# A change to a kernel

A Trainium2 kernel in Tile. Each change is traced through the code before it is run; then its result is given, and at the end why.

## The reference

~~~python
import numpy as np
import jax
import jax.numpy as jnp
def _softmax(x, axis=-1):
    return jax.nn.softmax(x, axis=axis)
def _gelu(x):
    return jax.nn.gelu(x, approximate=True)
def _silu(x):
    return jax.nn.silu(x)
def _sigmoid(x):
    return jax.nn.sigmoid(x)
def _layernorm(x, axis=-1, eps=1e-5):
    m = jnp.mean(x, axis=axis, keepdims=True)
    v = jnp.var(x, axis=axis, keepdims=True)
    return (x - m) / jnp.sqrt(v + eps)
def _scatter_add(tgt, idx, src, axis=0):
    return tgt.at[idx].add(src)
def _segment_sum(src, seg, n):
    return jax.ops.segment_sum(src, seg, n)
kernel_name = 'mk_adj_resnorm_d1_adj_64_67bb22'
def setup_inputs(seed: int = 0):
    np.random.seed(seed)
    _w = jnp.asarray
    def _rec_inputs():
        import jax
        import jax.numpy as jnp
        _gk = jax.random.key(seed)
        x = -0.000929 + 1 * jax.random.normal(jax.random.fold_in(_gk, 1), (8, 2048, 64), jnp.float32)
        _w = (1.0 + jnp.arange(2048, dtype=jnp.float32)) ** -0.5
        _w = _w / _w.mean()
        _pij = jnp.clip(0.00390625 * _w[:, None] * _w[None, :], 0.0, 1.0)
        _a = jax.random.uniform(jax.random.fold_in(_gk, 2), (2048, 2048)) < _pij
        adj = _a.astype(jnp.int32)
        return x, adj
    x, adj = _rec_inputs()
    def _L0_gnn_setup():
        import jax, jax.numpy as jnp
        import numpy as np
        NEG = -1e+16
        LN_EPS = 1e-05
        def _gat_layer(h, mask, b):
            scores = jnp.einsum('...nd,...md->...nm', h, h)
            scores = jnp.where(mask, scores, NEG)
            attn = jax.nn.softmax(scores, axis=-1)
            return jnp.einsum('...nm,...md->...nd', attn, h) + b
        key = jax.random.key(seed)
        ks = jax.random.split(key, 6)
        B, N, C, H, D = (8, 2048, 64, 4, 64)
        x = jax.random.normal(ks[0], (B, N, C), dtype=jnp.float32)
        graph = jax.random.randint(ks[1], (N, N), 0, 2, dtype=jnp.int32)
        bnd_h = float(np.sqrt(6.0 / (C + D)))
        Wh = jax.random.uniform(ks[2], (H, D, C), jnp.float32, -bnd_h, bnd_h)
        bh = jnp.zeros((H, D), jnp.float32)
        bnd_o = float(np.sqrt(6.0 / (H * D + D)))
        Wo = jax.random.uniform(ks[3], (D, H * D), jnp.float32, -bnd_o, bnd_o)
        bo = jnp.zeros((D,), jnp.float32)
        gamma = jnp.ones((D,), jnp.float32)
        beta = jnp.zeros((D,), jnp.float32)
        return {'x': x, 'graph': graph, 'Wh': Wh, 'bh': bh, 'Wo': Wo, 'bo': bo, 'gamma': gamma, 'beta': beta}
    _L0_gnn_all = _L0_gnn_setup()
    _L0_gnn_in = {k: v for k, v in _L0_gnn_all.items() if k in ('Wh', 'bh', 'Wo', 'bo', 'gamma', 'beta', )}
    del _L0_gnn_all
    return {
        "x": x,
        "adj": adj,
        "L0_gnn_Wh": _L0_gnn_in["Wh"],
        "L0_gnn_bh": _L0_gnn_in["bh"],
        "L0_gnn_Wo": _L0_gnn_in["Wo"],
        "L0_gnn_bo": _L0_gnn_in["bo"],
        "L0_gnn_gamma": _L0_gnn_in["gamma"],
        "L0_gnn_beta": _L0_gnn_in["beta"],
    }
def reference(x, adj, L0_gnn_Wh, L0_gnn_bh, L0_gnn_Wo, L0_gnn_bo, L0_gnn_gamma, L0_gnn_beta):
    import jax
    import jax.numpy as jnp
    def _L0_gnn_ref(x, graph, Wh, bh, Wo, bo, gamma, beta):
        import jax, jax.numpy as jnp
        import numpy as np
        NEG = -1e+16
        LN_EPS = 1e-05
        def _gat_layer(h, mask, b):
            scores = jnp.einsum('...nd,...md->...nm', h, h)
            scores = jnp.where(mask, scores, NEG)
            attn = jax.nn.softmax(scores, axis=-1)
            return jnp.einsum('...nm,...md->...nd', attn, h) + b
        B, N, C = x.shape
        H, D, _ = Wh.shape
        mask = graph + jnp.eye(N, dtype=graph.dtype) > 0
        h = jnp.einsum('bnc,hdc->bhnd', x, Wh)
        out_h = _gat_layer(h, mask[None, None], bh[None, :, None, :])
        cat = jnp.transpose(out_h, (0, 2, 1, 3)).reshape(B, N, H * D)
        z = jax.nn.leaky_relu(cat, negative_slope=0.2)
        h2 = jnp.einsum('bnk,dk->bnd', z, Wo)
        out2 = _gat_layer(h2, mask[None], bo)
        z2 = jax.nn.leaky_relu(out2, negative_slope=0.2)
        mu = jnp.mean(z2, axis=-1, keepdims=True)
        var = jnp.mean(jnp.square(z2 - mu), axis=-1, keepdims=True)
        out = (z2 - mu) * jax.lax.rsqrt(var + LN_EPS) * gamma + beta
        return out
    x = _layernorm(x + _L0_gnn_ref(x, adj, L0_gnn_Wh, L0_gnn_bh, L0_gnn_Wo, L0_gnn_bo, L0_gnn_gamma, L0_gnn_beta), axis=-1)
    return x
~~~

## The kernel

This version passes the check below. Parts that the changes do not touch are left out, as marked.

~~~python
from contextlib import ExitStack
import math
import concourse.bass as bass
import concourse.tile as tile
from concourse import mybir
from concourse.masks import make_identity
from concourse._compat import with_exitstack
F32 = mybir.dt.float32
I32 = mybir.dt.int32
BF16 = mybir.dt.bfloat16
U8 = mybir.dt.uint8
U16 = mybir.dt.uint16
# ... lines 13 to 28 left out
def general_kernel(ctx: ExitStack, tc: tile.TileContext, x, adj, Wh, bh, Wo, bo, gamma, beta, out):
    nc = tc.nc
    B, N, C = x.shape
    H, D, _ = Wh.shape
    P = 128
    NB = N // P
    GI = 2
    GR = GI * P
    NG = NB // GI
    HP = H // 2
    HALF = N // 2
    const = ctx.enter_context(tc.tile_pool(name="const", bufs=1))
    big = ctx.enter_context(tc.tile_pool(name="big", bufs=1))
    epool = ctx.enter_context(tc.tile_pool(name="epool", bufs=4 * GI))
    work = ctx.enter_context(tc.tile_pool(name="work", bufs=1))
    small = ctx.enter_context(tc.tile_pool(name="small", bufs=8))
    psum = ctx.enter_context(tc.tile_pool(name="psum", bufs=2, space=bass.MemoryType.PSUM))
# ... lines 46 to 49 left out
    turn = [0]
    def evacuate(dst, src):
        turn[0] += 1
        if turn[0] % 2:
            nc.scalar.copy(dst, src)
# ... lines 55 to 99 left out
    hNs = [big.tile([P, NB, 3, D], F32, name=f"hN{k}") for k in range(2)]
    h2N = big.tile([P, NB, 3, D], F32, name="h2N")
# ... lines 102 to 112 left out
    class Unit:
# ... lines 114 to 117 left out
        def prepare(self):
# ... lines 119 to 123 left out
            n, rows = self.n, slice(self.b2 * C, (self.b2 + 1) * C)
            w = whT[rows, self.hp * P:(self.hp + 1) * P]
            xt = xT[self.bp]
            self.hT = big.tile([P, N], F32, tag="hT", name=f"hT{n}")
            for c in range(N // 512):
                p = bank(f"ph{n}_{c}")
                nc.tensor.matmul(p, w, xt[rows, c * 512:(c + 1) * 512], start=True, stop=True)
                evacuate(self.hT[:, c * 512:(c + 1) * 512], p)
            self.hN = hNs[n % 2]
            for c in range(NB // 4):
                p = bank(f"pn{n}_{c}")
                for k in range(4):
                    m = 4 * c + k
                    nc.tensor.matmul(p[:, k * P:(k + 1) * P], xt[rows, m * P:(m + 1) * P], w,
# ... lines 138 to 141 left out
        def scores(self, g, step):
# ... lines 143 to 152 left out
            for c in range(HALF // 512):
                for j in range(2):
                    rows = slice(j * D, (j + 1) * D)
                    c0 = half * HALF + c * 512
                    nc.tensor.matmul(ps[j][:, c * 512:(c + 1) * 512], self.hT[rows, r * P:(r + 1) * P],
                                     self.hT[rows, c0:c0 + 512], start=True, stop=True)
# ... lines 159 to 167 left out
        def values(self, g, between):
            n = self.n
            O = [psum.tile([P, GR], F32, tag=f"o{j}", name=f"o{n}_{g}_{j}", bufs=1) for j in range(2)]
            def turned(m):
# ... lines 172 to 176 left out
                t = work.tile([P, 512], F32, tag="et", name=f"et{n}_{g}_{m}", bufs=2)
                if m % 8 in (1, 4, 7):
                    nc.vector.tensor_copy(t, p)
                else:
                    nc.scalar.copy(t, p)
                return t
            t = None
            for m in range(NB):
# ... lines 185 to 188 left out
                ahead = turned(m + 1) if m + 1 < NB else None
                for j in range(2):
                    nc.tensor.matmul(O[j], self.hN[:, m, j:j + 2, :].rearrange("p a d -> p (a d)"),
                                     t[:, j * GR:(j + 1) * GR], start=(m == 0), stop=(m == NB - 1))
# ... lines 193 to 197 left out
            rz = work.tile([P, GR], F32, tag="rz", name=f"rz{n}_{g}")
            z = work.tile([P, GR], F32, tag="z", name=f"z{n}_{g}")
# ... lines 200 to 207 left out
        def project(self, g, z):
            p = bank(f"pp{self.n}_{g}")
            w = woT[:, self.hp, :]
            rows = slice(self.b2 * D, (self.b2 + 1) * D)
            nc.tensor.matmul(p[rows, :GR], w, z, start=True, stop=True)
# ... lines 213 to 215 left out
            hT = h2T[rows, g * GR:(g + 1) * GR]
            hN = h2N[:, g * GI:(g + 1) * GI, 2 * self.b2, :]
            pn = p[:, GR:GR + GI * D].rearrange("p (i d) -> p i d", i=GI)
            if self.hp == 0:
                nc.vector.tensor_copy(hT, p[rows, :GR])
                nc.vector.tensor_copy(hN, pn)
            else:
                nc.vector.tensor_add(hT, hT, p[rows, :GR])
                nc.vector.tensor_add(hN, hN, pn)
        def finish(self, g, z):
# ... lines 226 to 231 left out
            rows = p.rearrange("p (s k d) -> p s k d", s=2, d=D)
            y = work.tile([P, K, D], F32, tag="y", name=f"y{n}_{g}", bufs=2)
            def norm(src, tag):
                st = small.tile([P, 4, K], F32, tag="st", name=f"st{n}_{g}_{tag}", bufs=2)
                sq = work.tile([P, K, D], F32, tag="rz", name=f"sq{n}_{g}_{tag}")
# ... lines 237 to 244 left out
            norm(rows[:, 0], 0)
            nc.vector.tensor_mul(y, y, gam.unsqueeze(1).to_broadcast([P, K, D]))
            nc.vector.tensor_add(y, y, bet.unsqueeze(1).to_broadcast([P, K, D]))
            nc.vector.tensor_add(y, y, rows[:, 1])
# ... lines 249 to 260 left out
    todo = [(u, g) for u in units for g in range(NG)]
# ... lines 262 to 264 left out
    for k, (u, g) in enumerate(todo):
# ... lines 266 to 277 left out
        if u.second and u.bp + 1 < B // 2:
            if g == NG - 5:
                xst = load_x(u.bp + 1)
            if g == NG - 3:
# ... lines 282 to 292 left out
def fast_kernel(ctx: ExitStack, tc: tile.TileContext, x, adj, Wh, bh, Wo, bo, gamma, beta, out, flag):
    nc = tc.nc
    B, N, C = x.shape
    H, D, _ = Wh.shape
    P = 128
    NB = N // P
# ... lines 299 to 302 left out
    ROW = Q * PW
    PO = 2 * (D + 1)
    NS = (N - BASE) // SET
    NG = (NS + 1) // 2
    M = SET * H
    GM = 2 * Q * SET
# ... lines 309 to 314 left out
    assert NS * SET == N - BASE and HUB % 4 == 0 and BASE <= HUB <= 64 and NS % S10 == 0 and (NS - ROT) % S10 == 0
# ... lines 316 to 331 left out
    const = ctx.enter_context(tc.tile_pool(name="const", bufs=1))
    dram = ctx.enter_context(tc.tile_pool(name="scratch", bufs=1, space=bass.MemoryType.DRAM))
    stage = ExitStack()
    early = stage.enter_context(tc.tile_pool(name="early", bufs=1))
    ROWS = 10
    rowp = stage.enter_context(tc.tile_pool(name="rowp", bufs=ROWS))
    work = stage.enter_context(tc.tile_pool(name="work", bufs=2))
    begin = ExitStack()
    psum = begin.enter_context(tc.tile_pool(name="psum", bufs=2, space=bass.MemoryType.PSUM))
    def two(name, tag="s", **kw):
        return psum.tile([P, 2, 512], F32, tag=tag, name=name, **kw)
    def half(k):
        return slice(k * 64, (k + 1) * 64)
    def rows_tile(name):
        return rowp.tile([P, Q, PW], F32, tag="rows", name=name)
# ... lines 347 to 363 left out
    table1 = dram.tile([N, ROW], F32, name="table1")
    table2 = dram.tile([N, ROW], F32, name="table2")
    NV = (NS + 7) // 8
    rall = const.tile([P, NG + 2, 8], F32, name="rall")
# ... lines 368 to 374 left out
    maskh = const.tile([P, NB, HUB * H], U8, name="maskh")
# ... lines 376 to 383 left out
    def start_x(i):
        t = xrow[i] = rows_tile(f"x{i}")
# ... lines 386 to 388 left out
        runs = list(spans(i * P, P))
# ... lines 390 to 395 left out
    def save_x(i):
        nc.sync.dma_start(out=table1[i * P:(i + 1) * P, :], in_=xrow[i].rearrange("n q c -> n (q c)"))
# ... lines 398 to 421 left out
    held = {}
# ... lines 423 to 425 left out
    def make_powers():
# ... lines 427 to 432 left out
        count = held["count"] = work.tile([P, 2, 512], F32, tag="xTg", name="count", bufs=3).rearrange("p a b -> p (a b)").bitcast(I32)
# ... lines 434 to 439 left out
    def make_numbers():
        n = HALFN // (SEG // 2)
        count = held.pop("count")
# ... lines 443 to 448 left out
    def weights():
        pw = two("pw")
# ... lines 451 to 458 left out
        for r in range(2):
            nc.scalar.copy(whT[half(r), :], pw[half(r), r, H * D:])
    def more_weights():
        po = two("po")
# ... lines 463 to 465 left out
    def turn(tp, rows):
        for q in range(Q):
            nc.tensor.transpose(tp[:, q * P:(q + 1) * P], rows[:, q, 1:1 + P], ident)
    def leaky(cat, n, name):
        z = work.tile([P, HP, 2, n], F32, tag="z", name=name, bufs=3)
# ... lines 471 to 497 left out
    def hub_mask():
        pm = two("pm")
        for m in range(NB):
# ... lines 501 to 511 left out
    def hub_by_sets(c):
        k = slice(c * SET // 4, (c + 1) * SET // 4)
        nc.scalar.copy(hubs.rearrange("n (s k) -> n s k", k=SET)[:, :, k],
                       hubm[:, BASE:].rearrange("n (k s) -> n s k", s=NS)[:, :, k])
    def hub_mask_sets():
        pm = [two(f"pms{k}") for k in range(2)]
# ... lines 518 to 528 left out
    def hub_columns():
        py = two("pyh")
# ... lines 531 to 536 left out
    def turn_x(i):
        tp = two(f"px{i}")
        turn(tp[:, 0, :], xrow[i])
        nc.scalar.copy(xT[:, :, i * P:(i + 1) * P], tp[:, 0, :].rearrange("c (q n) -> c q n", q=Q))
    def hub_scores(i, t, lower=False):
        sp = two(f"sh{i}_{t}")
# ... lines 543 to 561 left out
    def hub_values(i, t):
        for v in range(2):
            for k in range(2):
                for p in range(2):
                    for u in range(2):
                        c0 = (2 * p + k) * HW + (2 * v + u) * HV
                        nc.tensor.matmul(hubo[t][half(u), v, k * PO + p * K1:k * PO + (p + 1) * K1], es[t][:, c0:c0 + 64],
                                         xrow[i][:, 2 * t + k, sums(p)], start=(i == 0 and k == 0 and p == 0),
                                         stop=(i == NB - 1), skip_group_check=True)
    def hub_end(t):
        op = hubo[t][:, :, :2 * PO].rearrange("a v (k c) -> a v k c", k=2)
        r = rall[:, NG + t, :].rearrange("a (v k p) -> a v k p", v=2, k=2)
# ... lines 574 to 579 left out
    def hub_later(t, new):
        n = 2 * HUB
        osb = hub_osb[t]
        def turn_back():
# ... lines 584 to 587 left out
            ot = held["oth", t] = work.tile([P, H, n], F32, tag="ot", name=f"otbh{t}")
            nc.scalar.copy(ot.rearrange("c h (w n) -> c h w n", w=8),
                           pt.rearrange("c (w n) -> c w n", w=8)[:, :, :HV].rearrange("c w (n h) -> c h w n", h=H))
        def through_heads():
            cat = new(f"cath{t}", "C")
            project(held.pop(("oth", t)), cat, n)
            z = held["zh", t] = leaky(cat, n, f"zh{t}")
            leak(z)
        def to_table():
            z = held.pop(("zh", t))
# ... lines 598 to 616 left out
    def load_adj(r, t, m):
# ... lines 618 to 630 left out
        if m == 1:
# ... lines 632 to 634 left out
            for h in range(2):
# ... lines 636 to 643 left out
                assert c + w <= NS
# ... lines 645 to 652 left out
    def keep_keys(dst, pk):
        w = HALFN // (SEG // 2)
        nc.scalar.copy(dst.rearrange("p (j q) -> p j q", q=w), pk.rearrange("p b c -> p (b c)").rearrange("p (q j) -> p j q", q=w))
# ... lines 656 to 671 left out
    def pick(r):
# ... lines 673 to 675 left out
        def top(src, dst, last):
            def job():
# ... lines 678 to 680 left out
            return job
# ... lines 682 to 695 left out
        runs = [(64 * k, s0 + w_r * k, min(w_r, n_r - w_r * k)) for k in range((n_r + w_r - 1) // w_r)]
        def slots():
            nc.vector.tensor_copy(over[:, 2 * r + 1:2 * r + 2], best[:, P - 1:P])
            pb = two(f"pb{r}")[:, 0, :] if r == 0 else bank[0]
# ... lines 700 to 702 left out
            t = work.tile([P, 14, SET], I32, tag="member", name=f"spare{r}").rearrange("p s k -> p (s k)")
# ... lines 704 to 706 left out
        slots.turns = True
        todo.append(slots)
        def members(a, b):
            def job():
                w = b - a
                t = work.tile([P, 14, SET], I32, tag="member", name=f"member{a}")
# ... lines 713 to 717 left out
            return job
# ... lines 719 to 722 left out
    rows = {}
# ... lines 724 to 729 left out
    def gather(table, s, layer, new):
        t = rows[layer, s] = new(f"g{layer}_{s}")
        if layer == 1:
            s = set0(s // 2) + s % 2
        bound = {} if layer == 2 and place(s) < RING else dict(bounds_check=N - 1, oob_is_err=False)
        nc.gpsimd.indirect_dma_start(out=t.rearrange("n q c -> n (q c)"), out_offset=None, in_=table,
                                     in_offset=bass.IndirectOffsetOnAxis(ap=index[:, s:s + 1], axis=0), **bound)
    def own_rows(m):
        s0, w = quad(m)
        t = held["x", m] = work.tile([P, 2 * GM], F32, tag="xo", name=f"xo{m}", bufs=2)
        src = xT[:, :, BASE:].rearrange("c q (k s) -> c s q k", s=NS)[:, s0:s0 + w]
        nc.gpsimd.tensor_copy(t[:, :w * Q * SET].rearrange("c (s q k) -> c s q k", s=w, q=Q), src)
    def columns(g, cat):
        n = quad(g // 2)[1] * Q * SET
        for k in range(2):
            nc.tensor.matmul(cat[:, k, :n], gram[:, g % 2 * 2 + k, :], held["x", g // 2][:, :n], start=True, stop=True)
    def keep_columns(g, cat):
        n = quad(g // 2)[1] * Q * SET
        if g % 2 == 0:
            held["y", g // 2] = work.tile([P, 2 * GM, H], F32, tag="yg", name=f"y{g // 2}", bufs=2)
        nc.scalar.copy(held["y", g // 2][:, :n, g % 2 * 2:g % 2 * 2 + 2], cat[:, :, :n].rearrange("p a n -> p n a"))
    def scores(g, sp):
        xt = held.pop(("T", 1, g)).rearrange("c j (q n) -> c j q n", q=Q)
        y = held["y", g // 2][:, g % 2 * GM:(g % 2 + 1) * GM, :].rearrange("p n h -> p (n h)")
# ... lines 754 to 770 left out
    def values(g, op):
        e = es[g % 2]
        rw = [rows.pop((1, 2 * g + j)) for j in range(2)]
# ... lines 774 to 779 left out
    def invert(g, op):
        v = op.rearrange("a j (k c) -> a (j k) c", k=2)[:, :, :2 * (D + 2)].rearrange("a w (s c) -> a w s c", s=2)
        osb = held["o", g] = work.tile([P, 4, 2, D], F32, tag="osb", name=f"osb{g}")
# ... lines 783 to 788 left out
    def turn_values(g, op):
        osb = held.pop(("o", g))
        for w in range(4):
            nc.tensor.transpose(turned(op)[:, w, :], osb[:RC, w].rearrange("a s c -> a (s c)"), ident[:RC, :RC])
    def keep_values(g, op):
        ot = held["ot", g] = work.tile([P, H, GM], F32, tag="ot", name=f"otb{g}")
        v = turned(op)
        for p in range(2):
            nc.scalar.copy(ot.rearrange("c h (p w n) -> c p h w n", p=2, w=4)[:, p],
                           v[:, :, p * 64:p * 64 + M].rearrange("c w (n h) -> c h w n", h=H))
    def second_maps(g, ph):
        z = held.pop(("z", g))
        for hp in range(HP):
            for p in range(2):
                src = z[:, hp, :, p * 4 * SET:(p + 1) * 4 * SET].rearrange("k s (w n) -> k s w n", w=4)
                dst = ph[half(p), :].rearrange("k (w s n) -> k s w n", w=4, s=2)
                nc.tensor.matmul(dst, woT[:, hp, :], src, start=(hp == 0), stop=(hp == HP - 1))
    def keep_own(g, ph):
        t = held["own", g] = work.tile([P, GM], F32, tag="own", name=f"own{g}")
        nc.vector.tensor_copy(t, ph)
        nc.gpsimd.tensor_copy(own[:, :, set0(g) * SET:(set0(g) + 2) * SET].rearrange("c q (j n) -> c j q n", j=2),
                              t.rearrange("c (j q n) -> c j q n", j=2, q=Q))
    def second_rows(g, pr):
        nc.tensor.transpose(pr, held.pop(("own", g)), ident)
    def keep_rows(g, pr):
        r = rowts[g % 4]
        nc.vector.tensor_tensor(r[:GM, 1:1 + P], pr, bob[:GM].rearrange("n p d -> n (p d)"), OP.add)
        dst = table2[BASE:, :].rearrange("(n s) (q c) -> s q n c", s=NS, q=Q)
        for j in range(2):
            (nc.scalar if j and g >= NG - 2 else nc.sync).dma_start(out=dst[set0(g) + j], in_=r[j * Q * SET:(j + 1) * Q * SET])
    xbs = [early.tile([P, 8, D], F32, name="xb"), share[5][:, :8 * D].rearrange("p (b d) -> p b d", b=8)]
    table3 = dram.tile([NV + 1, P, 8 * D], F32, name="table3")
    def nodes(v, ap, tile):
        four = tile.rearrange("(t n) b d -> n t b d", n=32)
        for a in range(2):
            s = 8 * v + 4 * a
            w = min(4, NS - s)
            if w <= 0:
                continue
            for t in range(4):
                p0 = t * 32 + a * SET
                rest = ap[2 * (t % 2) + t // 2::4, BASE:, :].rearrange("f (k s) c -> k f s c", s=NS)[1:, :, s:s + w, :]
                yield (tile[p0 + 1:p0 + SET].rearrange("p (f w) c -> p f (w c)", f=2)[:, :, :w * D],
                       rest.rearrange("k f s c -> k f (s c)"))
            for s1, node, n in firsts(s, w):
                for t in range(2):
                    k0 = s1 - s
                    yield (four[a * SET][2 * t:2 * t + 2].rearrange("u (f w) c -> u f (w c)", f=2)[:, :, k0 * D:(k0 + n) * D],
                           ap.rearrange("(f u v) n c -> v u f (n c)", f=2, u=2)[t, :, :, node * D:(node + n) * D])
    def load_own(v):
        t = xbs[v % len(xbs)]
        if v == NV:
            for p in range(2):
                nc.sync.dma_start(out=t[p * 64:p * 64 + HUB, :Q], in_=x[p::2, :HUB, :].rearrange("q n c -> n q c"))
            return
        for dst, src in nodes(v, x, t):
            nc.sync.dma_start(out=dst, in_=src)
    def add_beta(v):
        t = xbs[v % len(xbs)]
        nc.vector.tensor_tensor(t, t, bet.unsqueeze(1).to_broadcast([P, 8, D]), OP.add)
        nc.sync.dma_start(out=table3[v], in_=t.rearrange("p b d -> p (b d)"))
    todo = {}
    def more(n):
        for _ in range(n):
            if pieces:
                load_adj(*pieces.pop(0))
    make_powers()
    nc.gpsimd.memset(over, 0.0)
    nc.gpsimd.memset(cand, 0.0)
    make_lows()
    more(2)
    turn_x(0)
    weights()
    hub_links()
    hub_columns()
    load_x(2)
    load_x(3)
    picks = []
    def some(n):
        for _ in range(n):
            if picks:
                picks.pop(0)()
    def turns():
        return bool(picks) and getattr(picks[0], "turns", False)
    for e in es:
# ... lines 874 to 888 stand in the diff
            load_parameters()
            nc.gpsimd.memset(rall[:, NG:, :], 1.0)
            nc.gpsimd.memset(rall2, 1.0)
            for k in range(SET):
                nc.gpsimd.memset(bits[:, k:k + 1], N << k)
            nc.gpsimd.memset(shifts[:, 2:3], EPS)
            nc.gpsimd.memset(ones, 1.0)
            for t in rowts + xbs[:1]:
                nc.gpsimd.memset(t, 1.0)
        for t in range(2):
            hub_scores(i, t, i == 0 or i > 13 or i > 4 and t == 1)
            if t == 0 and i + 1 < NB:
                turn_x(i + 1)
            if pend:
                hub_values(*pend)
            pend = i, t
            if t == 1 and i == 0:
                hub_mask()
                more_weights()
                make_numbers()
            if t == 1 and i in (2, 4):
# ... lines 910 to 924 stand in the diff
        keep_columns(g, cat)
    hub_values(*pend)
    assert saved == NB
    rest = [job for job in picks if getattr(job, "later", False)]
# ... lines 929 to 944 stand in the diff
    def one(name, tag):
        return psum1.tile([P, 2, 512], F32, tag=tag, name=name)
    def late_two(name):
        return one(name, "S")
    NU = (NS + 3) // 4
    sets = [[NS - 1]] + [list(range(4 * u, 4 * u + 4)) for u in range(NU - 1)]
    assert NS % 8 == 1
    def side(u):
        return (u - 1) % 2 if u else 0
    bd = [t.rearrange("p (k q n) -> p k q n", k=4, q=Q) for t in (share[2][:, :512], share[2][:, 512:], share[4])]
    es2 = [t.rearrange("p (b k n) -> p b k n", b=2 * Q, k=4) for t in share[:2]]
    esh = [share[5][:, k * 488:(k + 1) * 488] for k in range(2)]
    ownb = share[3][:, :Q * 2 * HUB].rearrange("c (q p n) -> c q p n", q=Q, p=2)
    linked = maskh[:, 1:10, :].rearrange("p m n -> p (m n)")[:, :NS * SET].rearrange("p (s k) -> p s k", k=SET)
    def spread_own(u):
        w = len(sets[u])
        for p in range(2):
            src = own[half(p), :, sets[u][0] * SET:(sets[u][0] + w) * SET]
            nc.scalar.copy(bd[u % 3][half(p), :w, :, 16 * p:16 * p + SET], src.rearrange("c q (k n) -> c k q n", k=w))
    def clear_own():
        nc.vector.memset(ownb, 0.0)
        for p in range(2):
            nc.vector.tensor_copy(ownb[half(p), :, p, :], ownh[half(p)].rearrange("c t (k n) -> c (t k) n", k=2))
    def clear_ends():
        nc.vector.memset(es2[0][:, :, :, 2 * SET:], 1.0)
        nc.vector.memset(es2[0][:, :, :1, SET:2 * SET], 1.0)
    def link():
        for k in (slice(0, RING - 1), slice(NS - 1, NS)):
            nc.vector.tensor_scalar(index[:, k], index[:, k], N - 1, None, OP.bitwise_and)
        nc.vector.tensor_scalar(linked, mask.rearrange("p s (k h) -> p s k h", h=H)[:, :, :, 0], 0.0, None, OP.is_equal)
    W2 = D + 2
    hub_order = [NHB] + list(range(NHB))
    oh2 = bank[1]
    def hub_block(k, t):
        b = hub_order[k]
        rows["h", k] = t
        n = BASE if b == NHB else hub_sets(b)[1] * SET
        s0 = b * S10
        src = table2[:BASE, :] if b == NHB else table2[BASE:, :].rearrange("(k s) c -> s k c", s=NS)[s0:s0 + n // SET]
        nc.sync.dma_start(out=t.rearrange("n q c -> n (q c)")[:n], in_=src)
    def hub_scores2(k, sp):
        b = hub_order[k]
        n = BASE if b == NHB else hub_sets(b)[1] * SET
        held["sh", k] = sp
        for q in range(Q):
            if b == NHB:
                keys = ownh[:, q // 2, q % 2 * HUB:q % 2 * HUB + n]
            else:
                keys = own[:, q, b * S10 * SET:b * S10 * SET + n]
            nc.tensor.matmul(sp[:n, q * 2 * HUB:(q + 1) * 2 * HUB], keys, ownb[:, q, :, :].rearrange("c p n -> c (p n)"),
                             start=True, stop=True)
    def hub_lift2(k):
        b = hub_order[k]
        n = BASE if b == NHB else hub_sets(b)[1] * SET
        sp = held.pop(("sh", k))
        e = esh[k % 2]
        m = maskh[:n, 0, :].rearrange("p (k h) -> p k h", h=H)[:, :, 0] if b == NHB else maskt[:n, b, :]
        nc.vector.tensor_tensor(e[:n, :Q * 2 * HUB].rearrange("p (a n) -> p a n", a=2 * Q),
                                sp[:n, :Q * 2 * HUB].rearrange("p (a n) -> p a n", a=2 * Q),
                                m.unsqueeze(1).to_broadcast([n, 2 * Q, HUB]), OP.subtract)
        nc.scalar.activation(e[:n, :Q * 2 * HUB], e[:n, :Q * 2 * HUB], AF.Exp, bias=shifts[:n, 1:2], scale=1.0)
    def hub_values2(k):
        b = hub_order[k]
        first, last = k == 0, k == NHB
        n = BASE if b == NHB else hub_sets(b)[1] * SET
        e = esh[k % 2]
        rw = rows.pop(("h", k))
        for q in range(Q):
            for p in range(2):
                c0 = (2 * q + p) * HUB
                nc.tensor.matmul(oh2[half(p), q * W2 + p:q * W2 + p + K1], e[:n, c0:c0 + 64], rw[:n, q, sums(p)],
                                 start=(first and q == 0), stop=last, skip_group_check=True)
    def hub_step(k, sp):
        if k <= NHB:
            hub_scores2(k, sp)
            hub_lift2(k)
        if 0 < k <= NHB + 1:
            hub_values2(k - 1)
    def clear_esh():
        for k in range(2):
            nc.vector.memset(esh[k][:, Q * 2 * HUB:], 1.0)
    ahead_of_second = ([clear_own] + [lambda t=t: nc.vector.memset(t, 0.0) for t in bd + es2] + [clear_ends, link] +
                       [lambda u=u: spread_own(u) for u in range(1, 3)] + [clear_esh])
    picks = rest
    ready, done = FIRST, FIRST
    todo3 = [(1, 1, 1), (10, 2, 0), (14, 2, 1)]
    slow = hub_later(0, one) + hub_later(1, one)
    for i in range(-3, NG + 3):
        if 0 <= i + 1 < NG:
            sp = one(f"s{i + 1}", "S")
            scores(i + 1, sp)
            weigh(i + 1, sp)
        if i >= 1 and slow and len(slow) % 3:
            slow.pop(0)()
        cat = one(f"cat{i}", "C") if i <= NG else None
        if i > NG:
            cat = one(f"cat{i}", "S" if i == NG + 1 else "C")
        ph, pr = cat[:, 0, 384:384 + GM], cat[:GM, 1, 384:512]
# ... lines 1043 to 1049 stand in the diff
        if 0 <= i + 1 < NG:
            lift(i + 1)
        if 0 <= i < NG:
            op = one(f"o{i}", "O")
            values(i, op)
            invert(i, op)
        if 0 <= i + LOOK < NG and i > -3:
            for j in range(2):
                gather(table1, 2 * (i + LOOK) + j, 1, rows_tile)
        if NG - LOOK <= i < NG - 1:
            for j in range(2):
                k = 2 * (i - NG + LOOK) + j
                hub_block(k, rows_tile(f"gh{k}"))
        if i + 6 < NG and i % 2 == 0 and i >= -2:
            own_rows((i + 6) // 2)
        if i == 20:
            nc.gpsimd.memset(xbs[1], 1.0)
        if i % 2 == 0 and 0 <= (i - 30) // 2 <= NV:
            load_own((i - 30) // 2)
        if 0 <= i - 1 < NG:
            leak(held["z", i - 1])
        if i >= 0:
            if turns():
                some(1)
            if slow and len(slow) % 3 == 0:
                slow.pop(0)()
            more(1)
            if todo3 and i == todo3[0][0]:
                r = todo3.pop(0)[1:]
                make_keys(*r, late_two)
                if r == (1, 1):
                    picks += pick(1)
                    done = 2 * FIRST
            if not picks:
                ready = done
            if not picks and not todo3 and done < NS:
                picks = pick(2)
                done = NS
            assert i + 1 + LOOK >= NG or set0(i + 1 + LOOK) + 1 < ready
        if 0 <= i - 2 < NG:
            second_maps(i - 2, ph)
        if 0 <= i - 3 < NG:
            second_rows(i - 3, pr)
        if 2 <= i + 4 < NG + NG % 2:
            columns(i + 4, cat)
            keep_columns(i + 4, cat)
        if 0 <= i - 2 < NG:
            keep_own(i - 2, ph)
        if 0 <= i - 3 < NG:
            keep_rows(i - 3, pr)
        if i >= 53 and i % 2 and ahead_of_second:
            ahead_of_second.pop(0)()
        if i % 2 == 0 and 0 <= (i - 32) // 2 <= NV:
            add_beta((i - 32) // 2)
# ... lines 1104 to 1115 stand in the diff
    for k in range(3, 9):
        hub_step(k, one(f"sh{k}", "OSC"[k % 3])[:, 0, :])
    assert not picks and not pieces and not todo3 and done == NS and not ahead_of_second
    begin.close()
    stage.close()
    late = ctx.enter_context(tc.tile_pool(name="late", reuse_waits="tile", bufs=2))
    psum2 = ctx.enter_context(tc.tile_pool(name="psum2", reuse_waits="tile", bufs=1, space=bass.MemoryType.PSUM))
    def bank2(name, tag, bufs=1):
        return psum2.tile([P, 2, 512], F32, tag=tag, name=name, bufs=bufs)
    xts = [late.tile([P, 2, 512], F32, name=f"xts{k}", bufs=1) for k in range(4)]
    hrows = [late.tile([P, Q, PW], F32, name=f"hrows{k}", bufs=1) for k in range(6)]
    rowt2 = [late.tile([P, Q, PW], F32, name=f"rows2_{k}", bufs=1) for k in range(RING)]
    turned_e = psum2.tile([P, 512], F32, name="turned_e", bufs=1)
    def bank1(name):
        return psum2.tile([P, 512], F32, tag="T", name=name, bufs=3)
    def rows2(name):
        return rowt2[place(int(name[3:])) % RING]
    def gathers(u):
        for s in sets[u]:
            gather(table2, s, 2, rows2)
    for k in range(6):
        hub_block(8 + k, hrows[k])
    for u in range(LEAD):
        gathers(u)
    def scores2(u):
        w = len(sets[u])
        sp = bank[0].rearrange("p (k n) -> p k n", k=4)
        for k, s in enumerate(sets[u]):
            xt = held["T", 2, pair(s)].rearrange("c j (q n) -> c j q n", q=Q)
            for q in range(Q):
                nc.tensor.matmul(sp[q * 32:(q + 1) * 32, k, :], bd[u % 3][:, k, q, :], xt[:, s % 2, q, :], start=True, stop=True,
                                 tile_position=(0, q * 32))
        e = held["E", u] = late.tile([P, 4, P], F32, tag="eT", name=f"eT{u}", bufs=2)
        nc.scalar.activation(e[:, :w], sp[:, :w], AF.Exp, bias=shifts[:, 1:2], scale=1.0)
    def turn_scores(u):
        w = len(sets[u])
        e = held.pop(("E", u))
        te = turned_e.rearrange("p (k n) -> p k n", k=4)
        for k in range(w):
            nc.tensor.transpose(te[:, k, :], e[:, k, :], ident)
        held["te", u] = te
    def keep_scores(u, a):
        w = len(sets[u])
        te = held.pop(("te", u))
        on = linked[:, sets[u][0]:sets[u][0] + w, :]
        nc.vector.tensor_tensor(es2[a][:, :, :w, a * SET:(a + 1) * SET], te.rearrange("p k (b n) -> p b k n", n=16)[:, :, :w, :SET],
                                on.unsqueeze(1).to_broadcast([P, 2 * Q, w, SET]), OP.mult)
    def values2(op, sets, e, a, more):
        for k, s in enumerate(sets):
            rw = rows.pop((2, s))
            for f in range(2):
                for t in range(4):
                    q, p = 2 * f + t % 2, t // 2
                    nc.tensor.matmul(op[t * 32:(t + 1) * 32, f, k * W2 + p:k * W2 + p + K1], e[:, 2 * q + p, k, :],
                                     rw[:, q, sums(p)], start=(a == 0 and k == 0), stop=(k >= more), skip_group_check=True,
                                     tile_position=(0, t * 32))
    acts = []
    def catch_up():
        while acts:
            acts.pop(0)()
    def norm(name, i, vals, dens, nb, store, beside=False):
        y = late.tile([P, 8, D], F32, tag="y", name=f"y_{name}", bufs=6)[:, :nb]
        st = late.tile([P, 2, 8], F32, tag="st", name=f"st_{name}", bufs=6)[:, :, :nb]
        xr = late.tile([P, 8, D], F32, tag="xr", name=f"xr_{name}", bufs=3)
        if nb == 2:
            nc.sync.dma_start(out=xr[:, :2], in_=table3[i].rearrange("p (b d) -> p b d", d=D)[:, ::4])
        else:
            nc.sync.dma_start(out=xr.rearrange("p b d -> p (b d)"), in_=table3[i])
        row = lambda t: t.unsqueeze(1).to_broadcast([P, nb, D])
        col = lambda t: t.unsqueeze(2).to_broadcast([P, nb, D])
        flat = lambda t: t.rearrange("p b d -> p (b d)")
        sqs, roots = {}, {}
        def first():
            r = rall2[:, i, :nb]
            for p in range(2):
                nc.vector.reciprocal(r[half(p)] if len(dens.shape) < 4 else r[half(p)].rearrange("p (f w) -> p f w", f=2),
                                     dens[half(p), ..., p * K1])
            nc.vector.tensor_tensor(y if len(vals.shape) < 4 else y.rearrange("p (f w) d -> p f w d", f=2), vals,
                                    col(r) if len(vals.shape) < 4 else
                                    r.rearrange("p (f w) -> p f w", f=2).unsqueeze(3).to_broadcast([P, 2, nb // 2, D]), OP.mult)
        def act():
            nc.vector.scalar_tensor_tensor(flat(y), flat(y), SLOPE, flat(y), OP.mult, OP.max)
        def mean(k):
            def job():
                nc.vector.tensor_reduce(st[:, k, :], y, AX.X, OP.add)
            return job
        def centre(k):
# ... lines 1203 to 1205 left out
            def job():
                nc.vector.scalar_tensor_tensor(y, col(st[:, k, :]), -1.0 / D, y, OP.mult, OP.add)
                acts.append(square)
            return job
        def var(k):
# ... lines 1211 to 1217 left out
            def job():
# ... lines 1219 to 1221 left out
            return job
# ... lines 1223 to 1256 left out
    def work_on(u, t):
        for job in jobs.pop((u, t), ()):
            job()
    def turn2(u, part):
        for s in part:
            if s % 2 == 0:
                held["T", 2, pair(s)] = xts[pair(s) % 4]
            tp = bank1(f"t2_{s}")
            turn(tp, rows[2, s])
            nc.scalar.copy(xts[pair(s) % 4][:, s % 2, :], tp)
# ... lines 1267 to 1285 left out
    for u in range(-3, NU + 6):
        if 0 <= u < NU:
# ... lines 1288 to 1295 left out
            if a == 1 or u == 0:
                parts = norm_sets((u - 1) // 2 if u else NV - 1, op)
                for job in parts[0][0]:
                    job()
# ... lines 1300 to 1335 left out
    assert not jobs and not acts
def gat_kernel(tc: tile.TileContext, x, adj, Wh, bh, Wo, bo, gamma, beta, out):
    nc = tc.nc
    with tc.tile_pool(name="flags", bufs=1, space=bass.MemoryType.DRAM) as pool:
# ... lines 1340 to 1367 left out
~~~

## The check

Each version is built for the chip and then run in the instruction-level simulator with its race detector on. The run must end, and the outputs must be finite and agree with the reference within bounds. A version can fail by a data race, a semaphore race, a deadlock, NaN or inf, wrong values, a read of memory that it has not written, or a refusal by the build. The simulator fills memory that was never written with NaN and refuses most reads of bytes that still belong to an earlier tile. Tile gives a tile its slot at its first write; tiles of one tag take their slots in the order in which the code first writes them, while other ready work may be reordered; a deadlock over slots is found when the kernel is built.

## Change 1, to the kernel above

~~~diff
--- before.py
+++ after.py
@@ -874,15 +874,24 @@
         nc.vector.memset(e[:, 4 * HW:], 1.0)
     pend = None
     saved = 0
+    LOOK = 5
     hubo += [two(f"oh{t}", "o") for t in range(2)]
     for i in range(NB):
         if ROWS <= i + 4 < NB:
             start_x(i + 4)
         if i + 4 < NB:
             load_x(i + 4)
-        more(2 if i < 5 or i > 13 else 1)
+        if i == NB - 1:
+            assert not any(getattr(job, "turns", False) for job in picks)
+            for g in range(LOOK - 2):
+                for j in range(2):
+                    gather(table1, 2 * g + j, 1, rows_tile)
+                if g == 0:
+                    own_rows(0)
+                    own_rows(1)
+        more(2 if i < 5 or i == NB - 1 else 1)
         for _ in range(0 if i < 4 else 1 if i < 9 else 2):
-            if saved <= i:
+            if saved < min(i + 2, NB):
                 save_x(saved)
                 saved += 1
         if i == 9:
@@ -910,15 +919,18 @@
                 make_keys(0, (i - 2) // 2, two)
                 if i == 4:
                     picks = pick(0)
-            if t == 1 and i == 11:
+            if t == 1 and i == 13:
                 make_keys(1, 0, two)
             if t == 0 and 9 <= i < 13:
                 hub_by_sets(i - 9)
             if t == 0 and i == 13:
                 hub_mask_sets()
             some(2)
-    own_rows(0)
-    own_rows(1)
+    tp = two("t_0")
+    for j in range(2):
+        turn(tp[:, j, :], rows[1, j])
+    held["T", 1, 0] = work.tile([P, 2, 512], F32, tag="xTg", name="xTg0", bufs=3)
+    nc.scalar.copy(held["T", 1, 0], tp)
     for g in range(2):
         cat = two(f"cat_{g}")
         columns(g, cat)
@@ -929,16 +941,12 @@
     for job in picks:
         if job not in rest:
             job()
-    LOOK = 5
-    for g in range(LOOK - 2):
-        for j in range(2):
-            gather(table1, 2 * g + j, 1, rows_tile)
     for t in range(2):
         hub_end(t)
     for e in es:
         nc.vector.memset(e[:, 16 * M:16 * M + 64 - M], 1.0)
     begin.close()
-    psumk = ctx.enter_context(tc.tile_pool(name="psumk", bufs=1, space=bass.MemoryType.PSUM))
+    psumk = ctx.enter_context(tc.tile_pool(name="psumk", reuse_waits="tile", bufs=1, space=bass.MemoryType.PSUM))
     bank = [psumk.tile([P, 512], F32, name=f"bank{k}") for k in range(2)]
     begin = ExitStack()
     psum1 = begin.enter_context(tc.tile_pool(name="psum1", reuse_waits="tile", bufs=1, space=bass.MemoryType.PSUM))
@@ -1043,7 +1051,7 @@
         if 0 <= i - 1 < NG:
             project(held.pop(("ot", i - 1)), cat, GM)
             held["z", i - 1] = leaky(cat, GM, f"z{i - 1}")
-        if 0 <= i + 2 < NG:
+        if 0 < i + 2 < NG:
             t = held["T", 1, i + 2] = work.tile([P, 2, 512], F32, tag="xTg", name=f"xTg{i + 2}", bufs=3)
             for k in range(2):
                 nc.scalar.copy(t[:, k, :], bank[k])
@@ -1104,12 +1112,12 @@
         for _ in range((2 if i < 22 or i % 2 else 1) if i >= 0 else 0):
             if not turns():
                 some(1)
-        if 0 <= i + 3 < NG:
+        if 0 < i + 3 < NG:
             turn(bank[0], rows[1, 2 * (i + 3)])
         if 0 <= i < NG:
             turn_values(i, op)
             keep_values(i, op)
-        if 0 <= i + 3 < NG:
+        if 0 < i + 3 < NG:
             turn(bank[1], rows[1, 2 * (i + 3) + 1])
         if NG - 3 <= i < NG:
             hub_step(i - NG + 3, bank[0])
~~~

### Trace

**Step 1. The hunks in order.**
- 874: defines `LOOK` early. At `i == NB - 1` it adds an assert, six `gather` calls into tag "rows" (10 slots) and `own_rows(0)`, `own_rows(1)` (tag "xo", 2 slots). It changes the counts of `more`, and the `save_x` bound from `saved <= i` to `saved < min(i + 2, NB)`.
- 910: `make_keys(1, 0, two)` moves from i=11 to i=13. After the loop, group 0 is turned into a new PSUM tile `t_0` (tag "s") and copied to `xTg0` (tag "xTg", 3 slots).
- 929: the old gathers go, and `psumk` gets `reuse_waits="tile"`.
- 1043 and 1104: the `0 <=` guards become `0 <`, which drops group 0 from both bank turns and from the `xTg` copy.

**Step 2. Is `table1` whole before the gathers?** The gathers read arbitrary rows of `table1`, so all 16 `save_x` calls must precede them. Count `saved`: i=4..8 saves one per trip, ending at 5. At i=9 it is 7, i=10 gives 9, i=11 gives 11, i=12 gives 13. At i=13 the bound is 15, so rows 13 and 14 go and it is 15. At i=14 the bound is 16, so row 15 goes and it is 16. The gathers stand at i=15, later in program order. With the old bound, i=13 would stop at 14 and i=14 at 15, leaving block 15 unsaved; the new bound is what makes the move possible. `table1` is a tile of a DRAM pool, so Tile places the wait on the DMA's completion. `assert saved == NB` holds.

**Step 3. Does an earlier save read an unloaded row?** `save_x(14)` runs at i=13; `start_x(14)` and `load_x(14)` ran at i=10. `save_x(15)` runs at i=14; its load ran at i=11. At i=12, rows 11 and 12 were loaded at i=7 and i=8. Each load precedes its save, so no unloaded row is saved.

**Step 4. Slots of "rows".** Ten slots: x0..x9, then x10..x15 after x0..x5. The next six, g1_0..g1_5, follow x6..x11. The last readers are `save_x(11)` at i=12 and `hub_values(11, 1)`, issued at i=12, t=0 through `pend`. Both precede i=15 in the code. x12..x15 keep their slots; x14's and x15's values come later but their slots are not claimed until group 4 at i=-1 of the main loop. No circular wait is formed. The out-of-range rows that `oob_is_err=False` skips would leave bytes of x6..x11. What the fill-in rule does with these rests on left-out lines; the slot sequence is the same six as before the move, so nothing is newly exposed.

**Step 5. Is `index` final at i=15?** Formerly the gathers followed `for job in picks: if job not in rest: job()`. Now some jobs of `pick(0)` may remain. The new assert rejects any remaining job with `turns`, and only `slots` carries it: `slots.turns = True`. From i=4, t=1 through i=14, t=1, `some(2)` runs 21 times, popping up to 42 jobs. The length of `picks` and the lines of `slots` and `members` that write `index` are left out. Printed traces point to `slots`: it handles `best`, the transposition bank and `spare`, while `members` makes "member" tiles. If a `members` job wrote `index`, gathers could read too early. This stays an open risk, not a shown fault.

**Step 6. `own_rows` earlier.** It reads `xT[:, :, BASE:]` with a stride across the blocks. `turn_x(15)` runs at i=14, t=0, so the last block is copied before i=15. The tiles take the two "xo" slots; `columns(0)` and `columns(1)` read `held["x", 0]` after the loop, and group 2 and 3 read m=1. m=2 comes at i=-2, as before. On GpSimd, a gather and a following copy share a queue; the first needs `index` and `table1`, neither of which depends on `own_rows`, so the queue can drain.

**Step 7. `make_keys(1, 0)` at i=13, and `more`.** Does a later piece overwrite its keys first? Pieces issued: 2 before the loop, 10 by i=4, then one a trip: 19 at i=11, 21 at i=13. The lines of `load_adj` and the list `pieces` are left out. The old code bounds them if pieces are equal per (r, t): `make_keys(0, 1)` at i=4 had 12, so at most six each; `make_keys(1, 1)` came after 27. With six, (1, 0) is whole at 18, and r=2 begins at 25, after the 21 issued. The total by loop end falls from 25 to 24; two more by main i=1 give 26, above the 24 that (1, 1) needs. For (2, 0) at i=10: 24 + 11 = 35 asked for, above 30. For (2, 1) at i=14: 39 asked for, against at most 36. With six the counts close; another division is not visible.

**Step 8. The new turn.** `two("t_0")` is [P, 2, 512] in tag "s": two slots of two banks. The "o" tag takes the other four banks, eight in all, unchanged. `turn(tp[:, j, :], rows[1, j])` writes 4×128 columns in one bank, for j=0, 1. `rows[1, 0]` and `rows[1, 1]` are set by `gather`, since `t = rows[layer, s]` uses s before remapping. The copy goes PSUM to SBUF on ScalarE, fp32, legal. The transposes wait for the gathers and those wait for nothing after them, so TensorE is not caught in a cycle; `hub_values(*pend)` merely follows.

**Step 9. Main loop with group 0 gone.** At i=-3, `0 < 0` skips both turns. At i=-2, `0 < 0` skips the copy, and group 1 is turned into both banks. At i=-1, the copy makes `xTg1` from the banks, and `scores(0)` pops `("T", 1, 0)`, written in step 8. At i=0, `scores(1)` pops group 1. A middle trip, i=20, copies 22 and turns 23 as before; at i=NG-3 the last copy is NG-1. `xTg` slots: `count` is popped in `make_numbers`, then groups 0, 1, 2 follow in order. `rows[1, 0]` stays in the dict for `values(0)`.

**Step 10. `psumk` with per-tile waits.** The banks reuse space of the closed `psum`. First writes to `bank[0]` are full transposes at i=-2. `psum1` has the same setting; the wait then covers the earlier tile at those bytes, such as `t_0` or `oh`. `hub_end` reads the old `hubo` before that in the code. Tile tracks it; the Trainium skill warns that a collision of engines in a bank is an error, and a wait per old tile orders those accesses.

**Step 11. Weighing.** No printed line shows a fault. The riskiest access is the early gather: its `table1` side closes with `if saved < min(i + 2, NB)`, its `index` side with the assert over `turns`, provided `slots` finishes `index`. A failure, if any, would most likely be that assert at build, or a premature index. The forecast is a pass.

Verdict before the run: it passes the check (chance of passing: 77 in 100).

### Result

The version passed the check. It also gave the right result on a Trainium2 chip.

## Why change 1 passed

A near version produced NaN or inf:

~~~text
NonfiniteError: table1_98 has 1560 nan elements, 2.7777777777777777% of the runs that the gather moves
~~~

From that version to this one:

~~~diff
--- before.py
+++ after.py
@@ -892,5 +892,5 @@
         more(2 if i < 5 or i == NB - 1 else 1)
         for _ in range(0 if i < 4 else 1 if i < 9 else 2):
-            if saved <= i:
+            if saved < min(i + 2, NB):
                 save_x(saved)
                 saved += 1
~~~

The change moves the gathers from `table1` to the head of trip `i == NB - 1`, ahead of that trip's `save_x` calls. Tile takes dependencies from code order, so a save standing after a gather cannot feed it; the table must be whole when trip 14 ends.

`if saved < min(i + 2, NB):` does that. One save a trip in i=4..8 gives 5; two a trip then give 7, 9, 11 and 13 at i=12, 15 at i=13 and 16 at i=14. Rows 14 and 15 were loaded at i=10 and i=11.

With `if saved <= i:`, i=13 stops at 14 and i=14 at 15. `save_x(15)` then runs in trip 15 after the gathers, so rows 1920 to 2047 are unwritten when read. The message names `table1_98` and NaN, the simulator's fill for unwritten memory; one run in 36 that the gather moves, likely those whose index lies in block 15. `assert saved == NB` stands after the loop and misses it.

In the kernel before the change the old bound was harmless, since the gathers came after the loop and after that assert. The rule, from the task's statement of the simulator and the message, is that bytes must be written before they are read.

The trace in hindsight. The forecast was right. Step 2 decided it: it counted `saved` through both bounds and found that the old one leaves block 15 unsaved at i=15, which is the near version's failure. 

Steps 4, 5, 7 and 10 rested partly on unprinted matter: rows the bounded gather skips, the jobs in `picks` that write `index`, the division of `pieces`, and the meaning of `reuse_waits`. Step 5's 21 calls and 42 jobs and step 7's 19, 21, 24 and 26 recount correctly. The pass settles, for the simulated run, the doubts about a premature `index`, the new assert and unfinished keys; the lines that close them stay unprinted. The chip's right result is a separate finding.

To carry over. When a gather from a DRAM table moves ahead in a loop that also fills the table, count the stores issued before it in code order, trip by trip; an assert on the total after the loop does not show that they came first.
